# A change to a kernel

A Trainium2 kernel in Tile for eight cores. Each change is traced through the code before it is run; then its result is given, and at the end why.

## The inputs

From the reference program:

~~~python
kernel_name = 'mk_seq_postln_d1_jaxref_r4_73cf97'
~~~

The reference program's inputs, by name, type and shape, before any split over the cores:

~~~text
L0_attn_hidden_states: bfloat16 [2, 1024, 512]
L0_attn_Wq: bfloat16 [512, 2048]
L0_attn_Wk: bfloat16 [512, 2048]
L0_attn_Wv: bfloat16 [512, 2048]
L0_attn_Wo: bfloat16 [2048, 512]
L0_ffn_w_router: bfloat16 [512]
L0_ffn_wq: bfloat16 [512, 2048]
L0_ffn_bq: bfloat16 [2048]
L0_ffn_wk: bfloat16 [512, 1024]
L0_ffn_bk: bfloat16 [1024]
L0_ffn_wv: bfloat16 [512, 1024]
L0_ffn_bv: bfloat16 [1024]
L0_ffn_wo: bfloat16 [2048, 512]
L0_ffn_w_gate: bfloat16 [512, 2048]
L0_ffn_w_up: bfloat16 [512, 2048]
L0_ffn_w_down: bfloat16 [2048, 512]
L0_ffn_ln1_w: bfloat16 [512]
L0_ffn_ln2_w: bfloat16 [512]
~~~

## The kernel

This version passes the check below.

~~~python
import numpy as np
import concourse.bass as bass
from concourse import mybir
BF = mybir.dt.bfloat16
F16 = mybir.dt.float16
F32 = mybir.dt.float32
U32 = mybir.dt.uint32
ACT = mybir.ActivationFunctionType
ALU = mybir.AluOpType
AX = mybir.AxisListType
ALL = ("core_a", "core_b", "hbm")
def input_shard_spec():
    return {
        "L0_attn_Wq": (None, ALL),
        "L0_attn_Wk": (None, ALL),
        "L0_attn_Wv": (None, ALL),
        "L0_ffn_wq": (None, ALL),
        "L0_ffn_bq": (ALL,),
        "L0_ffn_wk": (None, ALL),
        "L0_ffn_bk": (ALL,),
        "L0_ffn_wv": (None, ALL),
        "L0_ffn_bv": (ALL,),
    }
def _tables():
    pos = np.arange(1024, dtype=np.float32)
    inv = (1.0 / 10000.0 ** (np.arange(0, 128, 2, dtype=np.float32) / np.float32(128))).astype(np.float32)
    ang = (pos[:, None] * inv[None, :]).astype(np.float32)
    cs = np.concatenate([np.cos(ang)] * 2 + [np.sin(ang)] * 2, axis=1).reshape(8, 128, 256)
    tok = (np.arange(8)[:, None, None] * 128 + np.arange(128)[None, :, None] + np.array([0, 1024])[None, None, :])
    r, q = np.arange(8)[:, None], np.arange(8)[None, :]
    thr = np.where(q < r, 1e-37, np.where(q == r, -3e38, 0.0)).astype(np.float32)
    thr = np.broadcast_to(thr[:, None, :], (8, 128, 8)).copy()
    own = np.where(np.arange(128)[:, None] < np.arange(128)[None, :], 1e-37, 0.0)
    return cs.astype(np.float16), tok.astype(np.float16), thr, own
def kernel(tc, ins, outs):
    import ml_dtypes
    nc = tc.nc
    out = outs[0]
    x = ins["L0_attn_hidden_states"]
    G8 = [list(range(8))]
    SC = 128.0 ** -0.5
    cs_np, tok_np, thr_np, own_np = _tables()
    cs_d = nc.inline_tensor(cs_np, name="cs_table")
    tok_d = nc.inline_tensor(tok_np, name="tok_table")
    thr_d = nc.inline_tensor(thr_np, name="thr_table")
    thro_d = nc.inline_tensor(own_np.astype(ml_dtypes.bfloat16), name="own_table")
    eye = np.eye(128, dtype=np.float32)
    eyeb_d = nc.inline_tensor(eye.astype(ml_dtypes.bfloat16), name="eye_bf")
    eyeh_d = nc.inline_tensor(eye.astype(np.float16), name="eye_h")
    eyef_d = nc.inline_tensor(eye, name="eye_f")
    iota_d = nc.inline_tensor(np.broadcast_to(np.arange(128, dtype=np.float16), (128, 128)).copy(), name="iota_f")
    corner = np.zeros((128, 384), np.float32)
    corner[64:, 0:64] = -1e30
    corner[:64, 320:384] = -1e30
    corner_d = nc.inline_tensor(corner.astype(ml_dtypes.bfloat16), name="corner")
    neg_d = nc.inline_tensor((eye * -1e30).astype(ml_dtypes.bfloat16), name="neg_eye")
    selm = np.zeros((128, 2, 128), np.float16)
    selm[0, 0, :] = 1.0
    selm[1:3, 1, :] = 1.0
    selm_d = nc.inline_tensor(selm, name="selm")
    nc.scalar.preload_act_table_set("natural_log_exp_and_others")
    with tc.sbuf_pool(name="w", bufs=1) as wp, tc.psum_pool(name="ps", bufs=2) as pp:
        pid = nc.sync.partition_id()
        def load(shape, dt, name, src, eng=None):
            t = wp.tile(shape, dt, name=name)
            (eng or nc.sync).dma_start(out=t[:], in_=src)
            return t
        idle = wp.tile([128, 512], BF, name="idle", tag="to0")
        nc.vector.memset(idle[:], 0.0)
        xx = wp.tile([128, 8192], BF, name="xx", tag="big")
        x0 = xx[:, 0:4096].rearrange("p (t d) -> p t d", d=512)
        xT0 = xx[:, 4096:8192].rearrange("p (k t) -> p k t", t=1024)
        x0v = x[0, :, :].rearrange("(t p) d -> p t d", p=128)
        nc.sync.dma_start(out=x0[:, 0:2, :], in_=x0v[:, 0:2, :])
        eyeb = load([128, 128], BF, "eyeb", eyeb_d[:, :])
        wqkv = [wp.tile([128, 4, 256], BF, name=f"w{nm}_sb") for nm in "qkv"]
        def loadw(i, eng):
            nm = ("L0_attn_Wq", "L0_attn_Wk", "L0_attn_Wv")[i]
            eng.dma_start(out=wqkv[i][:], in_=ins[nm].rearrange("(k p) n -> p k n", p=128))
        nc.sync.dma_start(out=x0[:, 2:4, :], in_=x0v[:, 2:4, :])
        loadw(0, nc.sync)
        loadw(1, nc.sync)
        nc.sync.dma_start(out=x0[:, 4:6, :], in_=x0v[:, 4:6, :])
        nc.sync.dma_start(out=x0[:, 6:8, :], in_=x0v[:, 6:8, :])
        loadw(2, nc.sync)
        cornerb = load([128, 384], BF, "cornerb", corner_d[:, :])
        nege = load([128, 128], BF, "nege", neg_d[:, :])
        eyeh = load([128, 128], F16, "eyeh", eyeh_d[:, :])
        xr = load([128, 2, 512], BF, "xr", x[:, bass.ds(pid * 128, 128), :].rearrange("b p d -> p b d"))
        cst = load([128, 256], F16, "cst", cs_d[bass.ds(pid, 1), :, :].rearrange("a p d -> (a p) d"))
        tok = load([128, 2], F16, "tok", tok_d[bass.ds(pid, 1), :, :].rearrange("a p d -> (a p) d"))
        wo_sb = wp.tile([128, 16, 512], BF, name="wo_sb")
        thr = load([128, 8], F32, "thr", thr_d[bass.ds(pid, 1), :, :].rearrange("a p r -> (a p) r"))
        thro = load([128, 128], BF, "thro", thro_d[:, :])
        eyef = load([128, 128], F32, "eyef", eyef_d[:, :])
        iota = load([128, 128], F16, "iota", iota_d[:, :])
        selt = load([128, 2, 128], F16, "selt", selm_d[:, :, :])
        wr = load([128, 512], BF, "wr", ins["L0_ffn_w_router"][:].partition_broadcast(128))
        ln_bf = wp.tile([128, 2, 4], BF, name="ln_bf")
        nc.sync.dma_start(out=ln_bf[:, 0, :], in_=ins["L0_ffn_ln1_w"].rearrange("(k p) -> p k", p=128))
        nc.sync.dma_start(out=ln_bf[:, 1, :], in_=ins["L0_ffn_ln2_w"].rearrange("(k p) -> p k", p=128))
        fin_w = wp.tile([128, 4, 512], BF, name="fin_w", tag="t4")
        nc.sync.dma_start(out=fin_w[:, :, 0:256], in_=ins["L0_ffn_wq"].rearrange("(k p) n -> p k n", p=128))
        nc.sync.dma_start(out=fin_w[:, :, 256:384], in_=ins["L0_ffn_wk"].rearrange("(k p) n -> p k n", p=128))
        nc.sync.dma_start(out=fin_w[:, :, 384:512], in_=ins["L0_ffn_wv"].rearrange("(k p) n -> p k n", p=128))
        bias_r = wp.tile([1, 384], BF, name="bias_r")
        nc.sync.dma_start(out=bias_r[:, 0:256], in_=ins["L0_ffn_bq"][:].unsqueeze(0))
        nc.sync.dma_start(out=bias_r[:, 256:384], in_=ins["L0_ffn_bk"][:].unsqueeze(0))
        bv_bf = wp.tile([128, 1], BF, name="bv_bf")
        nc.sync.dma_start(out=bv_bf[:], in_=ins["L0_ffn_bv"].rearrange("(h p) -> p h", p=128))
        fwo_sb = wp.tile([128, 16, 512], BF, name="fwo_sb")
        wg_sb = wp.tile([128, 4, 2048], BF, name="wg_sb")
        wd_sb = wp.tile([128, 16, 512], BF, name="wd_sb")
        def pieces(dst, nm, pat):
            src = ins[nm].rearrange(pat, p=128)
            n = dst.shape[1] // 4
            return [(dst[:, n * i : n * (i + 1), :], src[:, n * i : n * (i + 1), :]) for i in range(4)]
        bulk = pieces(wo_sb, "L0_attn_Wo", "(h p) n -> p h n") + pieces(fwo_sb, "L0_ffn_wo", "(h p) n -> p h n")
        bulk += pieces(wg_sb, "L0_ffn_w_gate", "(k p) n -> p k n") + pieces(wd_sb, "L0_ffn_w_down", "(h p) n -> p h n")
        def wait_for(d, inst):
            tc.add_manual_dep(
                d.ins,
                inst.ins.name,
                mybir.DependencyInfo(mybir.DependencyClass.Sync, mybir.DependencyReason.DATA),
                reason="bulk transfers leave the queues free for the exchanges",
            )
        def load_after(inst, n):
            for _ in range(n):
                dst, src = bulk.pop(0)
                wait_for(nc.sync.dma_start(out=dst, in_=src), inst)
        def behind(inst, prev):
            if prev is not None:
                tc.add_manual_dep(
                    inst.ins,
                    prev.ins.name,
                    mybir.DependencyInfo(mybir.DependencyClass.NoSync, mybir.DependencyReason.DATA),
                    reason="issue order",
                )
        ones_f = wp.tile([128, 128], F32, name="ones_f")
        nc.gpsimd.memset(ones_f[:], 1.0)
        ones_h = wp.tile([128, 1], F16, name="ones_h")
        nc.gpsimd.memset(ones_h[:], 1.0)
        mean_h = wp.tile([128, 128], F16, name="mean_h")
        nc.gpsimd.memset(mean_h[:], 1.0 / 512.0)
        eps5 = wp.tile([128, 1], F32, name="eps5")
        nc.gpsimd.memset(eps5[:], 1e-5)
        epsq = wp.tile([128, 1], F32, name="epsq")
        nc.gpsimd.memset(epsq[:], 0.25e-5)
        eps6 = wp.tile([128, 1], F32, name="eps6")
        nc.gpsimd.memset(eps6[:], 1e-6)
        ext = wp.tile([128, 2, 128], F16, name="ext")
        nc.gpsimd.memset(ext[:], 0.0)
        nc.gpsimd.tensor_copy(ext[:, :, 0], tok[:])
        ln_f = wp.tile([128, 2, 4], F32, name="ln_f")
        nc.gpsimd.tensor_copy(ln_f[:], ln_bf[:])
        bv_f = wp.tile([128, 1], F32, name="bv_f")
        nc.gpsimd.tensor_copy(bv_f[:], bv_bf[:])
        w7 = wp.tile([128, 4, 640], F16, name="w7")
        lnq = wp.tile([128, 4], F32, name="lnq")
        nc.gpsimd.tensor_scalar_mul(lnq[:], ln_f[:, 0, :], SC)
        for k in range(4):
            nc.gpsimd.tensor_scalar_mul(w7[:, k, 0:256], fin_w[:, k, 0:256], lnq[:, k : k + 1])
            nc.gpsimd.tensor_scalar_mul(w7[:, k, 256:384], fin_w[:, k, 256:384], ln_f[:, 0, k : k + 1])
            nc.gpsimd.tensor_scalar_mul(w7[:, k, 512:640], fin_w[:, k, 384:512], ln_f[:, 0, k : k + 1])
        nc.gpsimd.tensor_scalar_mul(w7[:, :, 384:448], w7[:, :, 320:384], -1.0)
        nc.gpsimd.tensor_copy(w7[:, :, 448:512], w7[:, :, 256:320])
        brow = wp.tile([128, 512], F16, name="brow")
        nc.gpsimd.memset(brow[:], 0.0)
        nc.gpsimd.tensor_scalar_mul(brow[0:1, 0:256], bias_r[:, 0:256], SC)
        nc.gpsimd.tensor_copy(brow[0:1, 256:384], bias_r[:, 256:384])
        nc.gpsimd.tensor_scalar_mul(brow[0:1, 384:448], brow[0:1, 320:384], -1.0)
        nc.gpsimd.tensor_copy(brow[0:1, 448:512], brow[0:1, 256:320])
        wsum = wp.tile([128, 1], F32, name="wsum")
        minus = wp.tile([128, 1], F16, name="minus")
        nc.gpsimd.tensor_scalar_mul(minus[:], eyeh[:, 0:1], -1.0)
        xT1 = wp.tile([128, 8, 4, 128], BF, name="xT1")
        rh = [[wp.tile([128, 8, 128], F16, name=f"rh{b}{h}") for h in range(2)] for b in range(2)]
        sall = [wp.tile([128, 8, 1], F32, name=f"sall{b}") for b in range(2)]
        rx = [wp.tile([128, 8, 64], F16, name=f"rx{b}") for b in range(2)]
        rxe = [wp.tile([128, 8, 48], F16, name=f"rxe{b}") for b in range(2)]
        hall = [wp.tile([128, 8, 64], F16, name=f"hall{b}") for b in range(2)]
        call = [wp.tile([128, 8, 96], F16, name=f"call{b}") for b in range(2)]
        ra = wp.tile([128, 8, 2, 2, 16], F16, name="ra")
        tall = [wp.tile([128, 8, 512], BF, name=f"tall{b}") for b in range(2)]
        fin_all = wp.tile([128, 2, 512], BF, name="fin_all")
        idx_all = wp.tile([128, 2], F32, name="idx_all")
        def ps(tag, shape, dt=F32):
            return pp.tile(shape, dt, name=f"ps_{tag}", tag=tag)
        shared = [xT1[:], fin_all[:], idx_all[:], ra[:]]
        for b in range(2):
            shared += [rh[b][0][:], rh[b][1][:], sall[b][:], rx[b][:], rxe[b][:], hall[b][:], call[b][:], tall[b][:]]
        with tc.collective(replica_groups=G8, shared_outs=shared, sems=20) as cc:
            sems = list(cc.sems)
            order = tc.manual_schedule(engines={mybir.EngineType.PE, mybir.EngineType.DVE, mybir.EngineType.Activation})
            order.__enter__()
            def exchange(dst, src, **kw):
                s = sems.pop()
                n = cc.remote_dma_broadcast_einops(dst, src, remote_sem=s, **kw)
                sent = cc.last_trigger
                cc.wait_inc(s, n, acquire=[dst])
                return sent
            def allgather(dst, src, pat="R p f -> S p R f", **kw):
                return exchange(dst, src, repeat=pat, **kw)
            def alltoall(dst, src):
                return exchange(dst, src, rearrange="R p S f -> S p R f")
            def xpose(t):
                pt = ps("A" if t % 2 else "B", [128, 4, 128], BF)
                for k in range(4):
                    nc.tensor.transpose(pt[:, k, :], x0[:, t, k * 128 : (k + 1) * 128], eyeb[:])
                if t % 2:
                    nc.scalar.activation(xT0[:, :, t * 128 : (t + 1) * 128], pt[:], ACT.Copy)
                else:
                    nc.vector.tensor_copy(xT0[:, :, t * 128 : (t + 1) * 128], pt[:])
            QT = [[wp.tile([128, 1024], F16, name=f"QT{b}{h}", tag=f"QT{h}") for h in range(2)] for b in range(2)]
            KT = [[wp.tile([128, 1024], F16, name=f"KT{b}{h}", tag=f"KT{h}") for h in range(2)] for b in range(2)]
            V = [wp.tile([128, 8, 256], F16, name=f"V{b}") for b in range(2)]
            def xcols(b, k, t0, t1):
                if b == 0:
                    return xT0[:, k, t0 * 128 : t1 * 128]
                return xT1[:, t0:t1, k, :] if t1 - t0 > 1 else xT1[:, t0, k, :]
            def proj(dst, w_sb, b, h, scale, c, gate=None):
                pq = ps("A", [128, 512])
                for k in range(4):
                    m = nc.tensor.matmul(pq[:], w_sb[:, k, h * 128 : (h + 1) * 128], xcols(b, k, 4 * c, 4 * c + 4), start=(k == 0), stop=(k == 3))
                    if k == 0:
                        behind(m, gate)
                nc.scalar.activation(dst[:, c * 512 : (c + 1) * 512], pq[:], ACT.Copy, scale=scale)
            def projV(b, t2, gate=None):
                pv = ps("A", [128, 2, 256])
                for u in range(2):
                    for k in range(4):
                        t = 2 * t2 + u
                        m = nc.tensor.matmul(pv[:, u, :], xcols(b, k, t, t + 1), wqkv[2][:, k, :], start=(k == 0), stop=(k == 3))
                        if u == 0 and k == 0:
                            behind(m, gate)
                nc.scalar.activation(V[b][:, 2 * t2 : 2 * t2 + 2, :], pv[:], ACT.Copy)
            def warm(n, tag="A", cols=512, src=None):
                w = ps(tag, [128, 512])
                src = wo_sb[:, 0, :] if src is None else src
                for _ in range(n):
                    nc.tensor.matmul(w[:, 0:cols], src[:, 0:128], src[:, 0:cols], start=True, stop=True)
            class Pair:
                pass
            def scores(b, h, i0):
                o = Pair()
                o.b, o.h, o.i0, o.rng, o.p, o.sm = b, h, i0, [], [], []
                banks = []
                for i in (i0, i0 + 1):
                    lo, hi = max(0, i - 1), min(7, i + 1)
                    n = hi - lo + 1
                    off = lo - (i - 1)
                    o.rng.append((i, lo, n, off))
                    s = ps("S", [128, 384])
                    banks.append(s)
                    a, e = off * 128, (off + n) * 128
                    nc.tensor.matmul(s[:, a:e], QT[b][h][:, i * 128 : (i + 1) * 128], KT[b][h][:, lo * 128 : (hi + 1) * 128], start=True, stop=True)
                for (i, lo, n, off), s in zip(o.rng, banks):
                    a, e = off * 128, (off + n) * 128
                    nmx = wp.tile([128, 1], F32, name="nmx", bufs=4)
                    sn = wp.tile([128, 384], F32, name="sn", bufs=3)
                    nc.vector.tensor_tensor_reduce(sn[:, a:e], s[:, a:e], cornerb[:, a:e], -1.0, 3e38, ALU.add, ALU.min, nmx[:])
                    p = wp.tile([128, 384], F16, name="p", bufs=4)
                    sm = wp.tile([128, 1], F32, name="sm", bufs=4)
                    nc.scalar.activation(p[:, a:e], sn[:, a:e], ACT.Exp, bias=nmx[:], scale=-1.0, accum_out=sm[:])
                    o.p.append(p)
                    o.sm.append(sm)
                return o
            def normalise(o):
                for (i, lo, n, off), p, sm in zip(o.rng, o.p, o.sm):
                    a, e = off * 128, (off + n) * 128
                    rs = wp.tile([128, 1], F32, name="rs", bufs=4)
                    nc.vector.reciprocal(rs[:], sm[:])
                    nc.vector.tensor_scalar_mul(p[:, a:e], p[:, a:e], rs[:])
            def transposes(o):
                o.tp = ps("T", [128, 2, 384], F16)
                for (i, lo, n, off), p in zip(o.rng, o.p):
                    for c in range(n):
                        c0 = (off + c) * 128
                        o.last = nc.tensor.transpose(o.tp[:, i - o.i0, c0 : c0 + 128], p[:, c0 : c0 + 128], eyeh[:])
            def probs(o, eng):
                o.pT = wp.tile([128, 768], F16, name="pT", bufs=3)
                a = o.rng[0][3] * 128
                e = 384 + (o.rng[1][3] + o.rng[1][2]) * 128
                tpf = o.tp[:].rearrange("p u f -> p (u f)")
                if eng == "both":
                    nc.vector.tensor_copy(o.pT[:, a:384], tpf[:, a:384])
                    nc.scalar.activation(o.pT[:, 384:e], tpf[:, 384:e], ACT.Copy)
                elif eng == "dve":
                    nc.vector.tensor_copy(o.pT[:, a:e], tpf[:, a:e])
                else:
                    nc.scalar.activation(o.pT[:, a:e], tpf[:, a:e], ACT.Copy)
            def values(o, av):
                for i, lo, n, off in o.rng:
                    for c in range(n):
                        c0 = (i - o.i0) * 384 + (off + c) * 128
                        nc.tensor.matmul(av[:, (i % 4) * 128 : (i % 4 + 1) * 128], V[o.b][:, lo + c, o.h * 128 : (o.h + 1) * 128], o.pT[:, c0 : c0 + 128], start=(c == 0), stop=(c == n - 1))
            def Q(b, h, c):
                return lambda: proj(QT[b][h], wqkv[0], b, h, SC, c)
            def K(b, h, c):
                return lambda: proj(KT[b][h], wqkv[1], b, h, 1.0, c)
            def Vp(b, t2):
                return lambda: projV(b, t2)
            z = [wp.tile([128, 512], F16, name=f"z{b}") for b in range(2)]
            cr = [wp.tile([128, 1], F32, name=f"cr{b}") for b in range(2)]
            sc = [wp.tile([128, 1], F32, name=f"sc{b}") for b in range(2)]
            xsT = wp.tile([128, 4, 2, 16], F32, name="xsT")
            hown = wp.tile([128, 2, 64], F16, name="hown")
            cow = wp.tile([128, 2, 6, 16], F16, name="cow")
            qx = [wp.tile([128, 2, 2, 128], F16, name=f"qx{b}") for b in range(2)]
            kx = [wp.tile([128, 2, 2, 128], F16, name=f"kx{b}") for b in range(2)]
            ga = wp.tile([128, 8, 2, 2, 16], F16, name="ga")
            fv = [wp.tile([128, 128], F16, name=f"fv{b}") for b in range(2)]
            Y = [None, None]
            def wo_part(b, h, g0=0, g1=8):
                if h == 0 and g0 == 0:
                    Y[b] = ps("A", [128, 512])
                    nc.tensor.matmul(Y[b][:], eyeb[:], xr[:, b, :], start=True, stop=False)
                for g in range(g0, g1):
                    m = nc.tensor.matmul(Y[b][:], rh[b][h][:, g, :], wo_sb[:, 2 * g + h, :], start=False, stop=(h == 1 and g == 7))
                return m
            lnst = {}
            def score_stats(b):
                y = Y[b]
                st = wp.tile([128, 6], F32, name="st")
                mv = wp.tile([128, 2], F32, name="mv")
                nc.vector.bn_stats(st[:], y[:])
                nc.vector.bn_aggr(mv[:], st[:])
                rstd = wp.tile([128, 1], F32, name="rstd")
                nc.scalar.activation(rstd[:], mv[:, 1:2], ACT.Ln, bias=eps5[:])
                nc.scalar.activation(rstd[:], rstd[:], ACT.Exp, scale=-0.5)
                lnst[b] = mv, rstd
            def score_send(b):
                y, (mv, rstd) = Y[b], lnst[b]
                yw = wp.tile([128, 1], F32, name="yw")
                junk = wp.tile([128, 512], BF, name="junk", tag="sn", bufs=3)
                nc.vector.scalar_tensor_tensor(junk[:], y[:], 1.0, wr[:], ALU.mult, ALU.mult, accum_out=yw[:])
                t0 = wp.tile([128, 1], F32, name="t0")
                nc.vector.tensor_scalar(t0[:], mv[:, 0:1], wsum[:], yw[:], ALU.mult, ALU.subtract)
                nc.vector.scalar_tensor_tensor(sc[b][:], t0[:], -1.0, rstd[:], ALU.mult, ALU.mult)
                allgather(sall[b][:], sc[b][:])
            def score_rows(b):
                y, (mv, rstd) = Y[b], lnst[b]
                nmr = wp.tile([128, 1], F32, name="nmr")
                nc.vector.scalar_tensor_tensor(nmr[:], mv[:, 0:1], -1.0, rstd[:], ALU.mult, ALU.mult)
                nc.scalar.activation(z[b][:], y[:], ACT.Identity, bias=nmr[:], scale=rstd[:])
                nc.vector.tensor_copy(ext[:, b, 1:2], sc[b][:])
                nc.vector.tensor_sub(ext[:, b, 2:3], sc[b][:], ext[:, b, 1:2])
                nc.vector.tensor_scalar(cr[b][:], mv[:, 1:2], rstd[:], rstd[:], ALU.mult, ALU.mult)
                nc.scalar.activation(cr[b][:], cr[b][:], ACT.Ln, bias=epsq[:])
                nc.scalar.activation(cr[b][:], cr[b][:], ACT.Exp, scale=-0.5)
            tos = {}
            def make_rows(b):
                tos[b] = wp.tile([128, 512], BF, name="to", tag=f"to{b}")
                nc.scalar.activation(tos[b][:], z[b][:], ACT.Copy, scale=cr[b][:])
            def spread_rows(b):
                return allgather(tall[b][:], tos[b][:])
            def store_rows(b, inst):
                d = nc.sync.dma_start(out=out[b, :, :].rearrange("(r p) f -> p r f", p=128), in_=tall[b][:])
                wait_for(d, inst)
            srs = [wp.tile([128, 128], F32, name=f"srs{b}", tag="srs") for b in range(2)]
            gms = {}
            POOL_R = (6, 7)
            dgs = {}
            def own_diag(b):
                dgs[b] = wp.tile([128, 128], F32, name="dg")
                nc.vector.tensor_scalar_mul(dgs[b][:], eyef[:], sc[b][:])
            def own_row(b):
                srow = ps("B", [128, 128])
                nc.tensor.matmul(srow[:], ones_f[:], dgs[b][:], start=True, stop=True)
                nc.scalar.activation(srs[b][:], srow[:], ACT.Copy)
            def compare(b):
                gms[b] = wp.tile([128, 9, 128], F16, name="gm", tag="t4") if b == 0 else gms[0]
                gm = gms[b]
                nc.vector.scalar_tensor_tensor(gm[:, 8, :], srs[b][:], sc[b][:], thro[:], ALU.subtract, ALU.is_lt)
                for r in range(8):
                    eng = nc.gpsimd if r in POOL_R else nc.vector
                    gms["last"] = eng.tensor_scalar(gm[:, r, :], srs[b][:], sall[b][:, r, :], thr[:, r : r + 1], ALU.subtract, ALU.is_lt)
            sel = wp.tile([128, 128], F16, name="sel")
            def rank(b):
                rk = ps("B", [128, 1])
                for n, r in enumerate((8, 0, 1, 2, 3, 4, 5, 6, 7)):
                    nc.tensor.matmul(rk[:], gms[b][:, r, :], ones_h[:], start=(n == 0), stop=(n == 8))
                nc.vector.tensor_scalar(sel[:], iota[:], rk[:], None, ALU.is_equal)
            gxt = {}
            def gather_x(b):
                gxt[b] = gx_t = wp.tile([128, 896], F16, name="gx", tag=f"KT{b}")
                gx = gx_t[:, 0:512].rearrange("p (s k c) -> p s k c", s=8, k=4)
                for u in range(2):
                    g = ps("T", [128, 2, 128])
                    for k in (0, 1):
                        nc.tensor.matmul(g[:, k, :], z[b][:, (2 * u + k) * 128 : (2 * u + k + 1) * 128], sel[:], start=True, stop=True)
                    gv = g[:].rearrange("p k (s c) -> p s k c", c=16)
                    if u == 0 or b == 0:
                        nc.scalar.activation(gx[:, :, 2 * u : 2 * u + 2, :], gv, ACT.Copy)
                    else:
                        nc.vector.tensor_copy(gx[:, :, 2:4, :], gv)
                return alltoall(rx[b][:], gx.rearrange("p s k c -> p s (k c)"))
            def gather_e(b):
                ge = gxt[b][:, 512:896].rearrange("p (s k c) -> p s k c", s=8, k=3)
                g = ps("T", [128, 3, 128])
                for k, lhs in enumerate((ext[:, b, :], cst[:, 0:128], cst[:, 128:256])):
                    nc.tensor.matmul(g[:, k, :], lhs, sel[:], start=True, stop=True)
                gv = g[:].rearrange("p k (s c) -> p s k c", c=16)
                if b == 0:
                    nc.scalar.activation(ge, gv, ACT.Copy)
                else:
                    nc.vector.tensor_copy(ge, gv)
                alltoall(rxe[b][:], ge.rearrange("p s k c -> p s (k c)"))
            sqs = {}
            def own_slots(b):
                xs = ps("A", [128, 64])
                for r in range(8):
                    nc.tensor.matmul(xs[:], eyeh[:], rx[b][:, r, :], start=(r == 0), stop=(r == 7))
                nc.scalar.activation(hown[:, b, :], xs[:], ACT.Copy)
                allgather(hall[b][:], hown[:, b, :])
                sqs[b] = wp.tile([128, 64], F16, name="sqo")
                nc.scalar.activation(sqs[b][:], xs[:], ACT.Square)
            def own_rows(b):
                ms = ps("T", [128, 16])
                for k in range(4):
                    nc.tensor.matmul(ms[:], mean_h[:], sqs[b][:, k * 16 : (k + 1) * 16], start=(k == 0), stop=(k == 3))
                lnm = wp.tile([128, 16], F32, name="lnm")
                nc.scalar.activation(lnm[:], ms[:], ACT.Ln, bias=eps6[:])
                xe = ps("T", [128, 48])
                for r in range(8):
                    nc.tensor.matmul(xe[:], eyeh[:], rxe[b][:, r, :], start=(r == 0), stop=(r == 7))
                co = cow[:, b]
                rro = wp.tile([128, 16], F32, name="rro")
                nc.vector.tensor_copy(co[:, 5, :], xe[:, 0:16])
                nc.scalar.activation(rro[:], lnm[:], ACT.Exp, scale=-0.5)
                nc.scalar.activation(co[:, 3, :], lnm[:], ACT.Exp, scale=0.5)
                nc.scalar.activation(co[:, 4, :], lnm[:], ACT.Exp, scale=-0.5)
                nc.vector.tensor_mul(co[:, 0:2, :], xe[:, 16:48].rearrange("p (j c) -> p j c", c=16), rro[:].unsqueeze(1).broadcast_to([128, 2, 16]))
                nc.vector.scalar_tensor_tensor(co[:, 2, :], xe[:, 16:32], -1.0, rro[:], ALU.mult, ALU.mult)
                allgather(call[b][:], co.rearrange("p j c -> p (j c)"))
            mk = [wp.tile([128, 128], BF, name=f"mk{b}") for b in range(2)]
            class Qkv:
                def __init__(self, b):
                    self.b, self.H, self.C = b, hall[b], call[b]
                    self.nk = 128 * (b + 1)
                    self.res, self.rs, self.pT = {}, {}, {}
                def project(self, i0, i1):
                    if i0 == 0:
                        self.pq = ps("A" if self.b else "S", [128, 4, 128])
                    for i in range(i0, i1):
                        for k in range(4):
                            nc.tensor.matmul(self.pq[:, i, :], w7[:, k, i * 128 : (i + 1) * 128], self.H[:, :, k * 16 : (k + 1) * 16], start=(i == 0 and k == 0), stop=False)
                def start(self):
                    self.hT = wp.tile([128, 4, 128], F16, name="hT", bufs=2)
                    self.eT = wp.tile([128, 2, 128], F16, name="eT", bufs=2)
                    nc.scalar.activation(self.hT[:].rearrange("p k (r c) -> p k r c", c=16), self.H[:].rearrange("p r (k c) -> p k r c", c=16), ACT.Copy)
                def tokens(self, prev):
                    behind(nc.gpsimd.tensor_copy(self.eT[:].rearrange("p j (r c) -> p j r c", c=16), self.C[:, :, 64:96].rearrange("p r (j c) -> p j r c", c=16)), prev)
                def keys(self):
                    b = self.b
                    nc.tensor.matmul(pkey[:, b * 128 : (b + 1) * 128], selt[:, 0, :], self.eT[:, 1, :], start=True, stop=True)
                    nc.tensor.matmul(pkey[:, 256 + 2 * b : 257 + 2 * b], self.eT[:, 1, :], minus[:], start=True, stop=True)
                    nc.tensor.matmul(pkey[:, 257 + 2 * b : 258 + 2 * b], self.eT[:, 0, :], eyeh[:, 0:1], start=True, stop=True)
                def mask(self):
                    b = self.b
                    nc.scalar.activation(mk[b][:], pkey[:, b * 128 : (b + 1) * 128], ACT.Relu, bias=col[:, 2 * b : 2 * b + 1])
                def bias(self):
                    for i in range(4):
                        nc.tensor.matmul(self.pq[:, i, :], brow[:, i * 128 : (i + 1) * 128], self.C[:, :, 48:64], start=False, stop=(i == 3))
                def vals(self):
                    for k in range(4):
                        nc.tensor.matmul(pv[:, self.b, :], self.hT[:, k, :], w7[:, k, 512:640], start=(k == 0), stop=(k == 3))
                def vals_out(self):
                    nc.scalar.activation(fv[self.b][:], pv[:, self.b, :], ACT.Copy, scale=col[:, 2 * self.b + 1 : 2 * self.b + 2])
                def rope(self):
                    b = self.b
                    pk = self.pq[:, 2:4, :].rearrange("p i (r c) -> p i r c", c=16)
                    for j in range(2):
                        cs = self.C[:, :, j * 16 : (j + 2) * 16].rearrange("p r (j c) -> p j r c", c=16)
                        nc.vector.tensor_mul(kx[b][:, j].rearrange("p i (r c) -> p i r c", c=16), pk, cs)
                    cs = self.C[:, :, 0:32].rearrange("p r (j c) -> p j r c", c=16)
                    for h in range(2):
                        q = self.pq[:, h, :].rearrange("p (r c) -> p r c", c=16).unsqueeze(1).broadcast_to([128, 2, 8, 16])
                        nc.vector.tensor_mul(qx[b][:, h].rearrange("p j (r c) -> p j r c", c=16), q, cs)
                def score(self, h):
                    b, nk = self.b, self.nk
                    s = ps("A" if b else "S", [128, 256])
                    o = b * 128
                    for j in range(2):
                        for u in range(2):
                            nc.tensor.matmul(s[:, o : o + 128], qx[b][:, h, j, :], kx[b][:, j, u, :], start=(j == 0 and u == 0), stop=False)
                    if b == 1:
                        for j in range(2):
                            for u in range(2):
                                nc.tensor.matmul(s[:, 0:128], qx[b][:, h, j, :], kx[0][:, j, u, :], start=False, stop=False)
                    nc.tensor.matmul(s[:, o : o + 128], nege[:], mk[b][:], start=False, stop=True)
                    nmx = wp.tile([128, 1], F32, name="fnmx", bufs=4)
                    nc.vector.tensor_reduce(nmx[:], s[:, 0:nk], axis=AX.X, op=ALU.max, negate=True)
                    p = wp.tile([128, 256], F16, name="fp", bufs=4)
                    sm = wp.tile([128, 1], F32, name="fsm", bufs=4)
                    nc.scalar.activation(p[:, 0:nk], s[:, 0:nk], ACT.Exp, bias=nmx[:], accum_out=sm[:])
                    self.res[h] = (p, sm)
                def inverse(self, h):
                    self.rs[h] = wp.tile([128, 1], F32, name="frs", bufs=4)
                    nc.vector.reciprocal(self.rs[h][:], self.res[h][1][:])
                def norm(self, h):
                    p, sm = self.res[h]
                    nc.vector.tensor_scalar_mul(p[:, 0 : self.nk], p[:, 0 : self.nk], self.rs[h][:])
                def turn(self, h0, h1, eng):
                    b, nk = self.b, self.nk
                    tp = ps("T", [128, (h1 - h0) * nk], F16)
                    self.pT[h0] = wp.tile([128, 256], F16, name="fpT", bufs=4)
                    for c in range(b + 1):
                        for h in range(h0, h1):
                            o = (c * (h1 - h0) + h - h0) * 128
                            nc.tensor.transpose(tp[:, o : o + 128], self.res[h][0][:, c * 128 : (c + 1) * 128], eyeh[:])
                    if eng == "act":
                        nc.scalar.activation(self.pT[h0][:], tp[:], ACT.Copy)
                    else:
                        nc.vector.tensor_copy(self.pT[h0][:], tp[:])
                def av(self, h0, h1, tag, eng):
                    b, n = self.b, (h1 - h0) * 128
                    av = ps(tag, [128, n])
                    for c in range(b + 1):
                        nc.tensor.matmul(av[:], fv[c][:], self.pT[h0][:, c * n : (c + 1) * n], start=(c == 0), stop=(c == b))
                    gv = ga[:, :, b, h0:h1, :]
                    avv = av[:].rearrange("p (h s c) -> p s h c", s=8, c=16)
                    if eng == "act":
                        nc.scalar.activation(gv, avv, ACT.Identity, bias=bv_f[:])
                    else:
                        nc.vector.tensor_scalar_add(gv, avv, bv_f[:])
            slots = [(b, h, i0) for b in range(2) for h in range(2) for i0 in (0, 2, 4, 6)]
            warm(11, "S", 256, idle[:])
            for t in range(4):
                xpose(t)
            warm(3, "S", 256, idle[:])
            Q(0, 0, 0)()
            K(0, 0, 0)()
            for t in range(4, 8):
                xpose(t)
            o = {0: scores(*slots[0])}
            Q(0, 0, 1)()
            K(0, 0, 1)()
            normalise(o[0])
            pt = ps("T", [128, 4, 128], BF)
            for k in range(4):
                nc.tensor.transpose(pt[:, k, :], xr[:, 1, k * 128 : (k + 1) * 128], eyeb[:])
            xT1o = wp.tile([128, 512], BF, name="xT1o", tag="to0")
            ev = nc.vector.tensor_copy(xT1o[:], pt[:].rearrange("p k t -> p (k t)"))
            allgather(xT1[:].rearrange("p r k t -> p r (k t)"), xT1o[:])
            load_after(ev, 2)
            fill = [
                [Vp(0, 0), Vp(0, 1)],
                [Vp(0, 2), Q(0, 1, 0)],
                [K(0, 1, 0), Vp(0, 3)],
                [K(0, 1, 1), Q(0, 1, 1)],
                [Q(1, 0, 0)],
                [K(1, 0, 0)],
                [K(1, 0, 1), Vp(1, 0)],
                [Vp(1, 1), Q(1, 0, 1)],
                [Q(1, 1, 0)],
                [Vp(1, 2), K(1, 1, 0)],
                [Vp(1, 3), K(1, 1, 1)],
                [Q(1, 1, 1)],
                [lambda: wo_part(0, 0, 0, 4), lambda: wo_part(0, 0, 4, 6)],
                [lambda: wo_part(0, 0, 6, 8), lambda: wo_part(0, 1, 0, 4)],
                [lambda: wo_part(0, 1, 4, 8)],
                [lambda: wo_part(1, 0, 0, 4), lambda: wo_part(1, 0, 4, 6)],
            ]
            chain = {
                14: lambda: score_stats(0),
                15: lambda: score_rows(0),
            }
            nload = [2, 2, 2, 1, 1, 2, 2, 1, 0, 2, 2, 1, 0, 0, 0, 0]
            state = {}
            def finish_values(m):
                b, h, i0 = slots[m]
                if i0 == 0:
                    state["aT"] = wp.tile([128, 8, 128], F16, name="aT", bufs=2)
                if i0 % 4 == 0:
                    state["av"] = ps("B", [128, 512])
                values(o[m], state["av"])
            def evac_values(m):
                b, h, i0 = slots[m]
                if i0 % 4 == 2:
                    q4 = (i0 // 4) * 4
                    avv = state["av"][:].rearrange("p (a f) -> p a f", f=128)
                    if m >= 9:
                        nc.vector.tensor_copy(state["aT"][:, q4 : q4 + 2, :], avv[:, 0:2, :])
                        nc.scalar.activation(state["aT"][:, q4 + 2 : q4 + 4, :], avv[:, 2:4, :], ACT.Copy)
                    else:
                        nc.vector.tensor_copy(state["aT"][:, q4 : q4 + 4, :], avv)
                if i0 == 6:
                    alltoall(rh[b][h][:], state["aT"][:])
            for n in range(16):
                if n < 15:
                    o[n + 1] = scores(*slots[n + 1])
                fs = fill[n]
                fs[0]()
                if n > 0:
                    finish_values(n - 1)
                transposes(o[n])
                if n > 0:
                    evac_values(n - 1)
                probs(o[n], "both" if n >= 10 else "dve" if n % 2 else "act")
                if n < 15:
                    normalise(o[n + 1])
                if n == 4:
                    wu_t = wp.tile([128, 8192], BF, name="wu_t", tag="big")
                    wu_sb = wu_t[:].rearrange("p (k n) -> p k n", k=4)
                    bulk.extend(pieces(wu_sb, "L0_ffn_w_up", "(k p) n -> p k n"))
                if n == 6:
                    nc.vector.reduce_sum(wsum[:], wr[:], axis=AX.X)
                for fn in fs[1:]:
                    fn()
                if n == 15:
                    score_send(0)
                    own_diag(0)
                    finish_values(15)
                    evac_values(15)
                if n in chain:
                    chain[n]()
                load_after(o[n].last, nload[n])
            assert not bulk
            wo_part(1, 0, 6, 8)
            warm(7, "S")
            own_row(0)
            compare(0)
            wo_part(1, 1)
            score_stats(1)
            score_send(1)
            own_diag(1)
            rank(0)
            warm(8, "S")
            own_row(1)
            score_rows(1)
            compare(1)
            behind(gather_x(0), gms["last"])
            warm(6, "S")
            gather_e(0)
            rank(1)
            make_rows(0)
            warm(2, "S")
            gather_x(1)
            gather_e(1)
            own_slots(0)
            make_rows(1)
            warm(3, "S")
            own_rows(0)
            warm(2, "S", 256)
            q0 = Qkv(0)
            q1 = Qkv(1)
            own_slots(1)
            q0.start()
            q0.project(0, 1)
            own_rows(1)
            q0.project(1, 4)
            q0.bias()
            q1.start()
            q1.project(0, 4)
            q1.bias()
            q0.rope()
            sent = spread_rows(0)
            sent = spread_rows(1)
            q0.tokens(sent)
            q1.tokens(sent)
            for b in range(2):
                behind(nc.gpsimd.tensor_copy(xsT[:, :, b, :], hown[:, b, :].rearrange("p (k c) -> p k c", c=16)), sent)
            pkey = ps("T", [128, 260])
            col = wp.tile([128, 4], F32, name="col")
            q0.keys()
            q1.keys()
            nc.scalar.activation(col[:], pkey[:, 256:260], ACT.Copy)
            q0.mask()
            q1.mask()
            pv = ps("B", [128, 2, 128])
            q0.vals()
            q1.vals()
            q0.vals_out()
            q1.vals_out()
            q1.rope()
            q0.score(0)
            q0.score(1)
            q1.score(0)
            q0.inverse(0)
            q1.score(1)
            q0.norm(0)
            q0.inverse(1)
            q1.inverse(0)
            q0.norm(1)
            q1.norm(0)
            q1.inverse(1)
            q0.turn(0, 2, "dve")
            q1.norm(1)
            q1.turn(0, 1, "act")
            q0.av(0, 2, "B", "act")
            q1.turn(1, 2, "dve")
            q1.av(0, 1, "B", "act")
            q1.av(1, 2, "S", "dve")
            alltoall(ra[:].rearrange("p r b h c -> p r (b h c)"), ga[:].rearrange("p s b h c -> p s (b h c)"))
            ix = ps("T", [16, 2])
            for b in range(2):
                nc.tensor.matmul(ix[:, b : b + 1], cow[:, b, 5, :], eyeh[:, 0:1], start=True, stop=True)
            ixs = wp.tile([16, 2], F32, name="ixs")
            nc.scalar.activation(ixs[:], ix[:], ACT.Copy)
            allgather(idx_all[:], ixs[:], "R p f -> S (R p) f")
            gs = ps("T", [128, 2, 16])
            nc.tensor.matmul(gs[:], selt[:, 1, :], cow[:, :, 5, :], start=True, stop=True)
            gt = wp.tile([128, 32], F32, name="gt")
            nc.scalar.activation(gt[:], gs[:].rearrange("p b c -> p (b c)"), ACT.Exp, scale=-1.0)
            warm(6, "S", 256)
            nc.vector.tensor_scalar_add(gt[:], gt[:], 1.0)
            nc.vector.reciprocal(gt[:], gt[:])
            idx_u = wp.tile([128, 2], U32, name="idx_u")
            nc.vector.tensor_copy(idx_u[:], idx_all[:])
            xsf = xsT[:].rearrange("p k b c -> p k (b c)")
            xo = ps("B", [128, 4, 2, 16])
            nc.tensor.matmul(xo[:], eyeh[:], hown[:].rearrange("p b (k c) -> p k b c", c=16), start=True, stop=False)
            for k in range(4):
                for hh in range(16):
                    m = nc.tensor.matmul(xo[:, k], fwo_sb[:, hh, k * 128 : (k + 1) * 128], ra[:, hh // 2, :, hh % 2, :], start=False, stop=(k == 3 and hh == 15))
            for b in range(2):
                store_rows(b, m)
            warm(2, "S", 256)
            xof = xo[:].rearrange("p k b c -> p k (b c)")
            h2 = wp.tile([128, 4, 32], F16, name="h2")
            nc.vector.tensor_mul(h2[:], xof, ln_f[:, 1, :].unsqueeze(2).broadcast_to([128, 4, 32]))
            sq2 = wp.tile([128, 4, 32], F16, name="sq2")
            nc.scalar.activation(sq2[:], xof, ACT.Square)
            hm = wp.tile([128, 16, 32], F16, name="hm")
            pgu, sg = {}, {}
            def gate_up(q, c0=0, c1=8):
                if c0 == 0:
                    pgu[q] = ps("A" if q % 2 else "S", [128, 8, 32])
                for c in range(c0, c1):
                    w = wg_sb if c < 4 else wu_sb
                    col = (4 * q + c % 4) * 128
                    for k in range(4):
                        nc.tensor.matmul(pgu[q][:, c, :], w[:, k, col : col + 128], h2[:, k, :], start=(k == 0), stop=(k == 3))
            def silu(q):
                gu = wp.tile([128, 4, 32], F32, name="gu", bufs=2)
                nc.vector.tensor_mul(gu[:], pgu[q][:, 0:4, :], rr2[:].unsqueeze(1).broadcast_to([128, 4, 32]))
                sg[q] = wp.tile([128, 4, 32], F32, name="sg", bufs=2)
                nc.scalar.activation(sg[q][:], gu[:], ACT.Silu)
            def product(q):
                nc.vector.tensor_mul(hm[:, 4 * q : 4 * q + 4, :], sg[q][:], pgu[q][:, 4:8, :])
            for q in range(4):
                if q == 0:
                    gate_up(0, 0, 3)
                    ms2 = ps("T", [128, 32])
                    for k in range(4):
                        nc.tensor.matmul(ms2[:], mean_h[:], sq2[:, k, :], start=(k == 0), stop=(k == 3))
                    rr2 = wp.tile([128, 32], F32, name="rr2")
                    nc.scalar.activation(rr2[:], ms2[:], ACT.Ln, bias=eps6[:])
                    nc.scalar.activation(rr2[:], rr2[:], ACT.Exp, scale=-0.5)
                    nc.scalar.preload_act_table_set("silu_and_others")
                    xd = wp.tile([128, 4, 32], F32, name="xd")
                    nc.vector.tensor_sub(xd[:], xof, xsf)
                    nc.vector.tensor_mul(xd[:], xd[:], gt[:].unsqueeze(1).broadcast_to([128, 4, 32]))
                    xg = wp.tile([128, 4, 32], F16, name="xg")
                    nc.vector.scalar_tensor_tensor(xg[:], xsf, 2.0, xd[:], ALU.mult, ALU.add)
                    gate_up(0, 3, 8)
                else:
                    gate_up(q)
                silu(q)
                if q > 0:
                    product(q - 1)
            product(3)
            nc.scalar.preload_act_table_set("natural_log_exp_and_others")
            dn = [ps("B", [128, 2, 32]) for _ in range(2)]
            for q in range(4):
                for k in range(4):
                    for c in range(4 * q, 4 * q + 4):
                        nc.tensor.matmul(dn[k // 2][:, k % 2, :], wd_sb[:, c, k * 128 : (k + 1) * 128], hm[:, c, :], start=(c == 0 and k % 2 == 0), stop=(c == 15 and k % 2 == 1))
            gr = wp.tile([128, 32], F32, name="gr")
            nc.vector.tensor_mul(gr[:], gt[:], rr2[:])
            fp = [ps("T", [32, 2, 128]) for _ in range(2)]
            for k in range(4):
                nc.tensor.matmul(fp[k // 2][:, k % 2, :], xg[:, k, :], eyeh[:], start=(k % 2 == 0), stop=False)
            fT = wp.tile([128, 4, 32], F16, name="fT", tag="sel")
            for u in range(2):
                nc.vector.tensor_mul(fT[:, 2 * u : 2 * u + 2, :], dn[u][:], gr[:].unsqueeze(1).broadcast_to([128, 2, 32]))
                for k in range(2 * u, 2 * u + 2):
                    nc.tensor.matmul(fp[u][:, k % 2, :], fT[:, k, :], eyeh[:], start=False, stop=(k % 2 == 1))
            fst = wp.tile([32, 2, 6], F32, name="fst")
            fmv = wp.tile([32, 2], F32, name="fmv")
            for u in range(2):
                nc.vector.bn_stats(fst[:, u, :], fp[u][:].rearrange("p k f -> p (k f)"))
            nc.vector.bn_aggr(fmv[:], fst[:])
            frs = wp.tile([32, 1], F32, name="frstd")
            nc.scalar.activation(frs[:], fmv[:, 1:2], ACT.Ln, bias=eps5[0:32, :])
            nc.scalar.activation(frs[:], frs[:], ACT.Exp, scale=-0.5)
            fob = wp.tile([32, 512], BF, name="fob")
            fnm = wp.tile([32, 1], F32, name="fnm")
            nc.vector.scalar_tensor_tensor(fnm[:], fmv[:, 0:1], -1.0, frs[:], ALU.mult, ALU.mult)
            nc.scalar.activation(fob[:, 256:512], fp[1][:].rearrange("p k f -> p (k f)"), ACT.Identity, bias=fnm[:], scale=frs[:])
            nc.vector.tensor_scalar(fob[:, 0:256], fp[0][:].rearrange("p k f -> p (k f)"), fmv[:, 0:1], frs[:], ALU.subtract, ALU.mult)
            allgather(fin_all[:], fob[:], "R (b p) f -> S (R p) b f", sizes={"b": 2, "p": 16})
            of = out[:, :, :].rearrange("b t f -> (b t) f")
            puts = [
                nc.gpsimd.indirect_dma_start(out=of, out_offset=bass.IndirectOffsetOnAxis(ap=idx_u[:, b : b + 1], axis=0), in_=fin_all[:, b, :], in_offset=None)
                for b in range(2)
            ]
            order.__exit__(None, None, None)
            tc.declare_no_dep(puts[1].ins, puts[0].ins, reason="the row numbers of the two batches are disjoint")
~~~

## The check

Each version is built for the chip and then run in the instruction-level simulator with its race detector on. The run must end, and the outputs must be finite and agree with the reference within bounds. A version can fail by a data race, a semaphore race, a deadlock, NaN or inf, wrong values, a read of memory that it has not written, or a refusal by the build. The simulator fills memory that was never written with NaN and refuses most reads of bytes that still belong to an earlier tile. Tile gives a tile its slot at its first write; tiles of one tag take their slots in the order in which the code first writes them, while other ready work may be reordered; a deadlock over slots is found when the kernel is built.

## Change 1, to the kernel above

~~~diff
--- before.py
+++ after.py
@@ -322,10 +322,10 @@
             def score_stats(b):
                 y = Y[b]
                 st = wp.tile([128, 6], F32, name="st")
-                mv = wp.tile([128, 2], F32, name="mv")
+                mv = wp.tile([128, 2], F32, name="mv", bufs=2)
                 nc.vector.bn_stats(st[:], y[:])
                 nc.vector.bn_aggr(mv[:], st[:])
-                rstd = wp.tile([128, 1], F32, name="rstd")
+                rstd = wp.tile([128, 1], F32, name="rstd", bufs=2)
                 nc.scalar.activation(rstd[:], mv[:, 1:2], ACT.Ln, bias=eps5[:])
                 nc.scalar.activation(rstd[:], rstd[:], ACT.Exp, scale=-0.5)
                 lnst[b] = mv, rstd
@@ -362,7 +362,7 @@
             POOL_R = (6, 7)
             dgs = {}
             def own_diag(b):
-                dgs[b] = wp.tile([128, 128], F32, name="dg")
+                dgs[b] = wp.tile([128, 128], F32, name="dg", tag="sn", bufs=3)
                 nc.vector.tensor_scalar_mul(dgs[b][:], eyef[:], sc[b][:])
             def own_row(b):
                 srow = ps("B", [128, 128])
@@ -557,15 +557,11 @@
                 [Vp(1, 2), K(1, 1, 0)],
                 [Vp(1, 3), K(1, 1, 1)],
                 [Q(1, 1, 1)],
-                [lambda: wo_part(0, 0, 0, 4), lambda: wo_part(0, 0, 4, 6)],
-                [lambda: wo_part(0, 0, 6, 8), lambda: wo_part(0, 1, 0, 4)],
-                [lambda: wo_part(0, 1, 4, 8)],
-                [lambda: wo_part(1, 0, 0, 4), lambda: wo_part(1, 0, 4, 6)],
+                [lambda: wo_part(0, 0, 0, 4)],
+                [lambda: wo_part(0, 0, 4, 8)],
+                [lambda: wo_part(1, 0, 0, 4)],
+                [lambda: wo_part(1, 0, 4, 8)],
             ]
-            chain = {
-                14: lambda: score_stats(0),
-                15: lambda: score_rows(0),
-            }
             nload = [2, 2, 2, 1, 1, 2, 2, 1, 0, 2, 2, 1, 0, 0, 0, 0]
             state = {}
             def finish_values(m):
@@ -609,22 +605,21 @@
                 for fn in fs[1:]:
                     fn()
                 if n == 15:
-                    score_send(0)
-                    own_diag(0)
                     finish_values(15)
                     evac_values(15)
-                if n in chain:
-                    chain[n]()
                 load_after(o[n].last, nload[n])
             assert not bulk
-            wo_part(1, 0, 6, 8)
-            warm(7, "S")
+            wo_part(0, 1)
+            score_stats(0)
+            wo_part(1, 1)
+            score_send(0)
+            own_diag(0)
+            score_stats(1)
+            score_rows(0)
+            score_send(1)
+            own_diag(1)
             own_row(0)
             compare(0)
-            wo_part(1, 1)
-            score_stats(1)
-            score_send(1)
-            own_diag(1)
             rank(0)
             warm(8, "S")
             own_row(1)
~~~

### Trace

1. The hunks in order.
   - `score_stats`: `mv` and `rstd` get `bufs=2`.
   - `own_diag`: `dg` moves from its own single slot to tag `sn`, `bufs=3`.
   - `fill[12..15]`: `wo_part(0,0)` runs at n=12 and 13, `wo_part(1,0)` at n=14 and 15. `chain` is removed.
   - n=15 body: `score_send(0)`, `own_diag(0)` and the `chain` lookup are removed.
   - Tail: `wo_part(0,1)`, `score_stats(0)`, `wo_part(1,1)`, `score_send(0)`, `own_diag(0)`, `score_stats(1)`, `score_rows(0)`, `score_send(1)`, `own_diag(1)`, then `own_row(0)`, `compare(0)`, `rank(0)`. `wo_part(1,0,6,8)` and `warm(7,"S")` go.

2. `mv`/`rstd`. Program order is now stats 0, send 0, stats 1, rows 0, send 1, later rows 1. Does stats 1 overwrite what rows 0 still needs? `lnst[b] = mv, rstd` keeps two handles. `mv` of batch 0 is still read by `nmr` and `cr` in `score_rows(0)`, after `nc.vector.bn_aggr(mv[:], st[:])` of batch 1. With one slot the DVE stream would wait on itself; with two, batch 1 takes the second slot. `rstd` likewise: batch 0 is read by `activation(z[b][:], ...)` after batch 1's Ln. Two tiles exist per tag in the whole kernel (`fmv` and `frstd` carry other names), so no third write needs a slot.

3. Single-slot neighbours. `st` of batch 0 is last read by `bn_aggr` in the same call, before batch 1's `bn_stats`. `yw` and `t0` are both consumed inside `score_send`; `nmr` inside `score_rows`. None of them is held across the new interleaving. `sc`, `z` and `cr` are separate per batch.

4. `dg` in tag `sn`. The slot size is the largest tile: `sn` is 384 × 4 = 1536 bytes, `junk` 512 × 2 = 1024, `dg` 128 × 4 = 512. All declare `bufs=3`. First writes after the last two softmax tiles: junk0, dg0, junk1, dg1. Can dg1 wait for a slot that frees only behind it? The `sn` tiles of the n=15 scores were read by the ACT Exp issued at n=14, earlier in the ACT order, so they free. Let junk0 hold a, dg0 b, junk1 c. dg0 stays live until `nc.tensor.matmul(srow[:], ones_f[:], dgs[b][:], ...)` in `own_row(0)`, which is written after `own_diag(1)`. dg1 needs one slot: junk0 has only its own write as accessor, so a is free by then. dg0 is untouched, and the cycle a single `dg` slot would have made does not arise. The operand is still SBUF F32 `eyef` with a pointer scalar `sc[b]`.

5. SBUF: `dg` gives back its own slot, while `mv` and `rstd` add 8 and 4 bytes of data. No meaningful growth, so no sum is needed.

6. PSUM tag A, two banks. n=11 uses A in `Q(1,1,1)`, evacuated by ACT in the same call. n=12: `Y[0] = ps("A", ...)`. n=13: no A. n=14: `Y[1]` takes the other A bank, one trip earlier than before. Does anything ask for a third A bank while both are held? `fill[13]` and `fill[15]` only continue existing groups; `scores` uses S, `finish_values` B, `transposes` T, and the remaining `warm` calls in the tail use S. The next A request is `own_slots(0)`, whose Y[0] readers (`bn_stats`, `junk`, `z`) all lie earlier. It closes.

7. Accumulation. For b=0: the identity has `start=True`, then g 0..3, 4..7 with h=0, then h=1 g 0..7 with stop at `h == 1 and g == 7`. For b=1: g 0..3 at n=14, 4..7 at n=15, then h=1 in the tail. Every product is present once: 1 + 16 matmuls for each batch; the dropped `wo_part(1,0,6,8)` is covered by `(4,8)`. Two groups are open together at n=14 onward. The Trainium skill's PSUM page makes `first_mm` clear bits over the 2 KiB bank it writes; Y[0] and Y[1] each fill a separate bank of 512 fp32, so Y[1]'s start cannot clear Y[0]'s bits. The open group is never read: `score_stats(0)` follows `wo_part(0,1)` in program order, and the dependency on the last matmul carries it.

8. Arrival of `rh`. `rh[1][0]` belongs to slots m=8..11; `evac_values(11)` runs at n=12 and calls `alltoall(rh[b][h][:], state["aT"][:])`. Its first read moves from n=15 to n=14. Is the send behind anything PE does later? It needs `av` of slots 10 and 11 and their copies, all written at n=12 or before, so a PE wait at n=14 on every core is fed by sends from every core's n=12. The read of `rh` follows `cc.wait_inc(s, n, acquire=[dst])` in the program. `rh[1][1]` is sent by `evac_values(15)` at n=15, before `wo_part(1,1)`. No cross-core cycle. `wo_sb` pieces are the first four in `bulk`, issued by n=1.

9. Exchange semaphores. Each exchange does `sems.pop()`. Count: xT1 1, rh 4, sall 2, rx 2, rxe 2, hall 2, call 2, tall 2, ra 1, fin 1, idx 1 = 20, equal to `sems=20`. The order changes (rh[1][1] now precedes sall[0]), but it is the same program on all cores, and each semaphore still has one exchange, so no wait can be met by another's increments.

10. Reads after the reorder. `compare(0)` reads `srs[0]`, `sc[0]` and `sall[0]`: all written or acquired earlier. `srs` has one slot: srs[0]'s readers in `compare(0)`, Pool rows 6 and 7 included, precede `own_row(1)` in the program, and they depend on nothing from it. `gather_x(0)` reads `z[0]`, produced by `score_rows(0)` now before `own_row(0)`; `gather_e(0)` reads `ext[:, 0, :]`, whose columns 1 and 2 come from the same call after `sc[0]`. `make_rows(0)` reads `cr[0]`, also set there. `wsum` is written at n=6. `dgs[1]` is written before `own_row(1)`.

11. Removed pieces. `chain` is referenced only by the deleted `if n in chain`. `warm(7,"S")` fed no value. `for fn in fs[1:]` accepts one-item lists. `score_rows(0)` still occurs once, `score_rows(1)` remains in the tail after `own_row(1)`, and its `lnst[1]` tiles are still held. B banks: slot 15's `av` is evacuated at n=15 before `own_row(0)` takes B.

12. Bank conflicts: PE writes Y[1] while DVE reads Y[0] for stats 0 and send 0; the banks differ. On Y[0], DVE's `junk` read and ACT's `z` read touch one bank; those are two engines within one tensor, which Tile serializes.

13. Weighing: no fault follows. The riskiest new access is `dg1`'s write while `dg0` waits for `own_row(0)`; `tag="sn", bufs=3` closes it, as `mv`/`rstd` `bufs=2` closes its twin. The forecast is a pass.

Verdict before the run: it passes the check (chance of passing: 92 in 100).

### Result

The version passed the check.

## Why change 1 passed

A near version deadlocked:

~~~text
concourse.bass_interp.DeadlockException: Deadlock detected!
Tile mv_1198 (needed by I-1200, InstBNStatsAggregate from kernel.py::327) is waiting for a slot of tag 'mv' (without tag= or offset=, a tile's tag is its name) of pool 'w' (bufs=1); all of that tag's slots are held by mv_1173.
If the tiles on a line above must be live at the same time, raise bufs= for their tag or give some of them another tag.
Core 0, ins I-1202, InstActivation from kernel.py::329 deadlocked waiting for instruction I-1200, InstBNStatsAggregate from kernel.py::327 to complete in instruction I-1202
[cut]
~~~

From that version to this one:

~~~diff
--- before.py
+++ after.py
@@ -323,8 +323,8 @@
                 y = Y[b]
                 st = wp.tile([128, 6], F32, name="st")
-                mv = wp.tile([128, 2], F32, name="mv")
+                mv = wp.tile([128, 2], F32, name="mv", bufs=2)
                 nc.vector.bn_stats(st[:], y[:])
                 nc.vector.bn_aggr(mv[:], st[:])
-                rstd = wp.tile([128, 1], F32, name="rstd")
+                rstd = wp.tile([128, 1], F32, name="rstd", bufs=2)
                 nc.scalar.activation(rstd[:], mv[:, 1:2], ACT.Ln, bias=eps5[:])
                 nc.scalar.activation(rstd[:], rstd[:], ACT.Exp, scale=-0.5)
@@ -363,5 +363,5 @@
             dgs = {}
             def own_diag(b):
-                dgs[b] = wp.tile([128, 128], F32, name="dg")
+                dgs[b] = wp.tile([128, 128], F32, name="dg", tag="sn", bufs=3)
                 nc.vector.tensor_scalar_mul(dgs[b][:], eyef[:], sc[b][:])
             def own_row(b):
~~~

The place most likely to break is the slots whose tiles now live across the other batch's work. In the new tail `score_stats(1)` is written before `score_rows(0)`, and `score_rows(0)` still reads batch 0's `mv` and `rstd` through `lnst[b]`. The engines named in `tc.manual_schedule` include DVE and Activation.

The near version shows the result with one slot: `mv_1198`, needed by an `InstBNStatsAggregate`, waits for tag `mv` with `bufs=1`, held by `mv_1173`. That is the `bn_aggr` of batch 1 waiting for batch 0's tile, whose last readers stand behind it. `bufs=2` on `mv` removes that wait. The printed part of the message names only `mv`; `rstd` has the same lifetime, so it would likely stall next (not run).

`dg` is the third such case: `own_diag(1)` now precedes `own_row(0)`, whose matmul reads `dgs[0]`. With one slot DVE would wait there for PE; that PE matmul needs nothing from the waiting write, but `score_stats(1)`, `score_rows(0)` and `score_send(1)` would already be past, so it would be a delay and not plainly a cycle (not run). Under `tag="sn", bufs=3` the wait is gone.

The rule, that a first write waits while earlier tiles hold every slot of its tag, comes from the message and the check's text.

On a chip. No chip run of this version is shown, and a pass in the simulator leaves that open.

The trace in hindsight. The forecast was right. Step 2 decided it, and the near version's message confirms its single-slot cycle for `mv`. Step 4 is false in "the cycle a single `dg` slot would have made": the reader that frees dg0 is the PE matmul of `own_row(0)`, which needs only `dgs[0]` and `ones_f`, and a B bank freed by slot 13's copies at n=14, all written before `own_diag(1)`; so one slot gives a DVE wait, no cycle in the printed order. Step 13 carries the same error on when it calls the `mv` and `rstd` case the twin of `dg1`'s. The sum of 20 exchanges, the 17 matmuls per batch and the 1536, 1024 and 512 bytes recount correctly. The build, which finds a deadlock over slots, settles the doubt on A banks; the result settles the doubt on `rh` arrival for the simulator only.

To carry over. When a reorder starts batch 1's statistics before batch 0's last reader, list every tile handed on through a dictionary such as `lnst` and check that its tag has a slot for each batch alive together, under a manual schedule that keeps the written order.
